# A change to a kernel

A Trainium2 kernel in raw Bass. Each change is traced through the code before it is run; then its result is given, and at the end why.

## The inputs

The reference program's inputs, by name, type and shape:

~~~text
x: float32 [1, 128, 256]
ctx_1024: float32 [1, 12544, 256]
mask_BxS2_bk1: bool [1, 12544]
mask_BxS2_ff1: float32 [1, 12544]
mask_BxSxS2_ik1: int32 [1, 128, 12544]
L0_xattn_w_kv: float32 [256, 2048]
L0_xattn_w_q: float32 [256, 1024]
L0_xattn_w_out1: float32 [1024, 256]
L0_xattn_w_out2: float32 [256, 256]
L0_xattn_gamma: float32 [256]
L0_attn_decay_logit: float32 []
L0_attn_out_scale: float32 []
L0_attn_q_scale: float32 [256]
L0_attn_k_scale: float32 [256]
L0_ffn_router_w: float32 [16, 256]
L0_ffn_router_bias: float32 [16]
L0_ffn_bank_mag: float32 [16, 256, 512]
L0_ffn_bank_freq: float32 [16, 256, 512]
L0_ffn_bank_phase: float32 [16, 512]
L0_ffn_bank_down: float32 [16, 512, 256]
L0_ffn_norm_w: float32 [256]
L1_xattn_Wq: float32 [256, 512]
L1_xattn_Wkv: float32 [256, 1024]
L1_xattn_Wo: float32 [512, 256]
L1_xattn_ln_x_g: float32 [256]
L1_xattn_ln_x_b: float32 [256]
L1_xattn_ln_l_g: float32 [256]
L1_xattn_ln_l_b: float32 [256]
L1_xattn_ln_o_g: float32 [256]
L1_xattn_ln_o_b: float32 [256]
L1_attn_ln_g: float32 [256]
L1_attn_ln_b: float32 [256]
L1_attn_mh_g: float32 [8, 64]
L1_attn_mh_b: float32 [8, 64]
L1_attn_W_up_l: float32 [512, 256]
L1_attn_b_up_l: float32 [512]
L1_attn_W_up_r: float32 [512, 256]
L1_attn_b_up_r: float32 [512]
L1_attn_W_down: float32 [256, 512]
L1_attn_b_down: float32 [256]
L1_attn_conv_w: float32 [4]
L1_attn_conv_b: float32 []
L1_attn_W_skip: float32 [512, 512]
L1_attn_b_skip: float32 [512]
L1_attn_W_i: float32 [8, 512]
L1_attn_b_i: float32 [8]
L1_attn_W_f: float32 [8, 512]
L1_attn_b_f: float32 [8]
L1_attn_W_o: float32 [512, 512]
L1_attn_b_o: float32 [512]
L1_attn_W_q: float32 [512, 512]
L1_attn_b_q: float32 [512]
L1_attn_W_k: float32 [512, 512]
L1_attn_b_k: float32 [512]
L1_attn_W_v: float32 [512, 512]
L1_attn_b_v: float32 [512]
L1_ffn_wr: float32 [256]
L1_ffn_br: float32 []
L1_ffn_W1: float32 [8, 256, 1024]
L1_ffn_b1: float32 [8, 1024]
L1_ffn_W2: float32 [8, 1024, 256]
L1_ffn_b2: float32 [8, 256]
L2_xattn_wq: float32 [256, 256]
L2_xattn_wk: float32 [256, 256]
L2_xattn_wv: float32 [256, 256]
L2_xattn_ln_gamma: float32 [256]
L2_xattn_ln_beta: float32 [256]
L2_xattn_dense_w: float32 [256, 256]
L2_xattn_dense_b: float32 [256]
L2_attn_W_qkv: float32 [256, 768]
L2_attn_W_o: float32 [256, 256]
L2_ffn_gate_w: float32 [8, 256]
L2_ffn_fc1_w: float32 [8, 1024, 256]
L2_ffn_fc1_b: float32 [8, 1, 1024]
L2_ffn_fc2_w: float32 [8, 1024, 256]
L2_ffn_fc2_b: float32 [8, 1, 256]
L3_attn_Wq: float32 [256, 256]
L3_attn_bq: float32 [256]
L3_attn_Wk: float32 [256, 256]
L3_attn_bk: float32 [256]
L3_attn_Wv: float32 [256, 256]
L3_attn_bv: float32 [256]
L3_attn_Wo: float32 [256, 256]
L3_attn_bo: float32 [256]
L3_ffn_g_info: float32 [12, 2, 256]
L3_ffn_W_qkv: float32 [256, 768]
L3_ffn_W_proj: float32 [256, 256]
L3_ffn_b_proj: float32 [256]
~~~

## The kernel

This version passes the check below. Parts that the changes do not touch are left out, as marked.

~~~python
from contextlib import ExitStack
import concourse.bass as bass
from concourse import mybir
ALU = mybir.AluOpType
ACT = mybir.ActivationFunctionType
AX = mybir.AxisListType
F32 = mybir.dt.float32
I32 = mybir.dt.int32
F32R = mybir.dt.float32r
T = 128
D = 256
DC = D // 128
S2 = 12544
CH = 896
CT = CH // 128
HALF = CH // 2
NCH = S2 // CH
ARENA = 51200
FAR = -2.0 ** 100
NEG = 954.0 * 2 ** 20
AHEAD = 8192
SOON = 4 * CH + 3 * DC * 512
SMALL = 2 * DC * D + 3 * D + 4 * DC * D
# ... lines 24 to 29 stand in the diff
    def __enter__(self):
        self.ctx.__enter__()
        self.arena = self.ctx.enter_context(self.nc.sbuf_tensor(f"{self.name}_sbuf", [128, self.arena_size], F32))
        if self.fast:
            self.fast_arena = self.ctx.enter_context(self.nc.sbuf_tensor(f"{self.name}_fast", [128, self.fast], F32R))
        self.psum = self.ctx.enter_context(self.nc.psum_tensor(f"{self.name}_psum", [128, 8, 512], F32))
        self.used = self.banks = self.used_fast = 0
# ... lines 37 to 44 stand in the diff
        for d in shape[1:]:
            n *= d
        if dt == F32R:
            assert self.used_fast + n <= self.fast, f"{self.name}: no room for {name}"
            v = self.fast_arena[0:shape[0], self.used_fast:self.used_fast + n]
            self.used_fast += n
        else:
            assert self.used + n <= self.arena_size, f"{self.name}: no room for {name}"
            v = self.arena[0:shape[0], self.used:self.used + n]
            self.used += n
            if dt != F32:
                v = v.bitcast(dt)
        names = "abcd"[:len(shape) - 1]
        if len(names) > 1:
            v = v.rearrange(f"p ({' '.join(names)}) -> p {' '.join(names)}", **dict(zip(names, shape[1:])))
        return v
    def ps(self, name, banks=1):
        at = self.banks
        self.banks += banks
        assert self.banks <= 8, f"{self.name}: no bank for {name}"
        return self.psum[:, at, :] if banks == 1 else self.psum[:, at:at + banks, :]
    def sem(self, name):
        if name not in self.sems:
            self.sems[name] = self.nc.alloc_semaphore(f"{self.name}_{name}")
        return self.sems[name]
    def hand_on(self, A, *names):
        for name in names:
            A["sems"][name] = self.nc.alloc_semaphore(f"{self.name}_ahead_{name}")
    def take_over(self, A, *names):
        for name in names:
            self.sems[name] = A["sems"].pop(name)
    def block(self):
        self.region = self.nc.Block()
        return self.region.__enter__()
def head_start(eng, s, *names):
    for name in names:
        eng.sem_inc(s.sem(name), 1)
def linker(eng, sem, base=0):
    count = [0]
    def link(ins):
        count[0] += 1
        ins.then_inc(sem, 1)
        eng.wait_ge(sem, base + count[0])
    link.count = count
    return link
def dve_moments(dve, link, src, st, mv, eps, done):
    link(dve.bn_stats(st, src))
    link(dve.bn_aggr(mv[:, 0:2], st))
    dve.tensor_scalar(mv[:, 1:2], mv[:, 1:2], eps, None, ALU.add).then_inc(done, 1)
def dve_rsqrt(dve, link, r, root, var):
    link(dve.reciprocal(r, root))
    link(dve.tensor_tensor(root, r, r, ALU.mult))
    link(dve.tensor_tensor(root, root, var, ALU.mult))
    link(dve.tensor_scalar(root, root, -0.5, 1.5, ALU.mult, ALU.add))
    link(dve.tensor_tensor(r, r, root, ALU.mult))
def dve_rescale(dve, link, dst, src, mv, var, std, done):
    half, r = mv[:, 3:4], mv[:, 2:3]
    dve.wait_ge(var, 1)
    link(dve.tensor_scalar(half, mv[:, 1:2], -0.5, None, ALU.mult))
    dve.wait_ge(std, 1)
    link(dve.reciprocal(r, r))
    link(dve.tensor_scalar(half, half, r, r, ALU.mult, ALU.mult))
    link(dve.scalar_tensor_tensor(out=r, in0=half, scalar=1.5, in1=r, op0=ALU.add, op1=ALU.mult))
    dve.tensor_scalar(dst, src, mv[:, 0:1], r, ALU.subtract, ALU.mult).then_inc(done, 1)
    dve.wait_ge(done, 1)
class NormX:
    def __init__(self, s, x, ident, ps):
        self.s, self.x, self.ident, self.ps = s, x, ident, ps
        self.st, self.mv = s.sb("x_st", [128, 6]), s.sb("x_mv", [128, 4])
        self.xn, self.xnT = s.sb("xn", [128, D]), s.sb("xnT", [128, DC, T])
    def dve(self, dve, link):
        s = self.s
        dve_moments(dve, link, self.x[:, :], self.st[:, :], self.mv, 1e-5, s.sem("x_var"))
        dve_rescale(dve, link, self.xn[:, :], self.x[:, :], self.mv, s.sem("x_var"), s.sem("x_std"), s.sem("xn"))
        dve.wait_ge(s.sem("xnT_ps"), 1)
        dve.tensor_copy(self.xnT[:, :, :], self.ps[:, 0:D].rearrange("p (c t) -> p c t", c=DC)).then_inc(s.sem("xnT"), 1)
    def act(self, act):
        s = self.s
        act.wait_ge(s.sem("x_var"), 1)
        act.activation(self.mv[:, 2:3], self.mv[:, 1:2], ACT.Sqrt).then_inc(s.sem("x_std"), 1)
# ... lines 125 to 132 left out
def finish(eng, ins, sem, n=1):
# ... lines 134 to 147 left out
class FirstParts:
# ... lines 149 to 151 left out
    def sp(self, sp):
        A = self.A
        raw, mean, rstd, weights = first_parts(A)
        sp.dma_start(raw, A["ctxT"][:, :, 0:CH]).then_inc(A["sems"]["raw_in"], 16)
        for name, dst in (("mean", mean), ("rstd", rstd)):
            sp.dma_start(dst, A["ctx_" + name][0:CH].partition_broadcast(128)).then_inc(A["sems"][name + "_in"], 16)
        for name, dst in zip(("wq", "wk", "wv"), weights):
            sp.dma_start(dst, A["L1_xattn_" + name]).then_inc(A["sems"][name + "_in"], 16)
class ProjectedAttention:
# ... lines 161 to 230 left out
        self.before = {use: uses[i - 2] for i, use in enumerate(uses) if i >= 2}
# ... lines 232 to 394 left out
    def pe_values(self, pe, m):
# ... lines 396 to 407 left out
        mm.then_inc(s.sem("values"), 1)
# ... lines 409 to 453 left out
    def act_group(self, act, use):
# ... lines 455 to 463 left out
        self.wait(act, "values", 4 * (u - 1))
# ... lines 465 to 477 left out
    def act_turned(self, act, m, a):
# ... lines 479 to 482 left out
        self.wait(act, "values", m - 1)
# ... lines 484 to 530 left out
        dve.memset(self.acc[:, :, :], 0.0).then_inc(s.sem("cleared"), 1)
        dve.memset(self.l[:, :], 0.0).then_inc(s.sem("cleared"), 1)
        dve.memset(self.far[:, :], -FAR).then_inc(s.sem("cleared"), 1)
        if self.mask_dram is None:
            dve.memset(self.bias[:, :, :], 0.0).then_inc(s.sem("cleared"), 1)
        dve.wait_ge(s.sem("cleared"), 4 if self.mask_dram is None else 3)
# ... lines 537 to 576 left out
    def dve_turned(self, dve, m, a):
        s = self.s
        i, n = 2 * m + a, m // self.P
        if self.tiles(n) > 4:
# ... lines 581 to 583 left out
            self.wait(dve, "values", m - 1)
            dve.tensor_copy(self.pT[:, i % 4, 4:CT, :], cols(self.turned_banks(m, a)[1], CT - 4)).then_inc(s.sem(f"ptb{a}"), 1)
    def dve_out(self, dve, m):
        s = self.s
        dve.wait_ge(s.sem("values"), m + 1)
# ... lines 589 to 678 left out
        pool.wait_ge(s.sem("cleared"), 3)
# ... lines 680 to 907 left out
def stage_l0_xattn(nc, A, x, ident):
    H = 16
    with Stage(nc, "l0x", fast=2 * (2 * DC * CH + 2 * DC * H * 64 + H // 2 * T + 2 * CH + DC * 512)) as s:
# ... lines 911 to 970 left out
def stage_l1_xattn(nc, A, x, ident):
    H = 8
    with Stage(nc, "l1x", fast=2 * (2 * DC * CH + 2 * DC * H * 64 + H // 2 * T + 2 * CH + DC * T), held=SOON) as s:
# ... lines 974 to 1030 left out
def stage_l2_xattn(nc, A, x, ident):
    with Stage(nc, "l2x", held=KEYS + SMALL) as s:
# ... lines 1033 to 1079 left out
        def _(dve):
# ... lines 1081 to 1097 left out
            num = ps_c[:, 0:DC * 136].rearrange("p (c e) -> p c e", c=DC)
            link(dve.tensor_scalar(den[:, :, :], num[:, :, 128:136], 1e-6, None, ALU.add))
            link(dve.reciprocal(den[:, :, :], den[:, :, :]))
            for c in range(DC):
                dve.tensor_tensor(att[:, c * 128:(c + 1) * 128].rearrange("p (h e) -> p h e", h=8),
                                         num[:, c, 0:128].rearrange("p (h e) -> p h e", h=8),
# ... lines 1104 to 1119 left out
class SmallWeights:
# ... lines 1121 to 1123 left out
    def sp(self, sp):
        A = self.A
        wq, wd, g, b, bd, qkv, out = small_weights(A)
        for name, dst, src in (("wq_in", wq, "L2_xattn_wq"), ("wd_in", wd, "L2_xattn_dense_w")):
            sp.dma_start(dst, A[src]).then_inc(A["sems"][name], 16)
        for name, dst, src in (("g_in", g, "L2_xattn_ln_gamma"), ("b_in", b, "L2_xattn_ln_beta"), ("bd_in", bd, "L2_xattn_dense_b")):
            sp.dma_start(dst, A[src].partition_broadcast(128)).then_inc(A["sems"][name], 16)
        for name, dst, src in (("w_qkv_in", qkv, "L2_attn_W_qkv"), ("w_out_in", out, "L2_attn_W_o")):
            sp.dma_start(dst, A[src]).then_inc(A["sems"][name], 16)
class LastKeys:
# ... lines 1134 to 1138 left out
    def act_keys(self, act, g):
        A = self.A
        for part, b in (("ctx_high", 0), ("ctx_low", 1), ("ctx_high", 2)):
            act.dma_start(self.kst[g][b:128:4, :].bitcast(F32), A[part][32 * g:32 * g + 32, :]).then_inc(A["sems"][f"k_in{g}"], 16)
# ... lines 1143 to 1159 left out
def stage_l3_xattn(nc, A, x, ident):
# ... lines 1161 to 1180 left out
    with Stage(nc, "l3x", fast=fast, held=HELD) as s:
# ... lines 1182 to 1219 left out
        before = {use: uses[i - 3] for i, use in enumerate(uses) if i >= 3}
# ... lines 1221 to 1226 left out
        def _(sp):
# ... lines 1228 to 1232 left out
            def values(q):
                g, seg = divmod(q, NS)
                wait(sp, "v", q - 1)
                sp.dma_start(v_in[:, q % 2, :, :, :].rearrange("p t a e -> p (t a e)"),
                             A["ctx_pairs"][:, g, seg * SEG * 32:(seg + 1) * SEG * 32]).then_inc(s.sem(f"v_in{q % 2}"), 16)
            values(0)
            values(1)
            for seg in range(NS):
                keys(1, seg)
            for q in range(P * NS):
                if q + 2 < P * NS:
                    values(q + 2)
# ... lines 1245 to 1248 left out
        def _(pe):
# ... lines 1250 to 1288 left out
            def values(i, u):
                pe.wait_ge(s.sem("v"), u // 7 + 1)
                pe.wait_ge(s.sem("p"), u + 1)
                if u == first[i]:
                    wait(pe, "outT", i)
                for h in range(2):
                    for a in range(2):
                        c = 2 * h + a
                        mm = pe.matmul(ps_o[32 * c:32 * c + 32, 0:T], v[:, u // 7 % 2, u % 7 * 2 + h, a, :], p[:, u % R, h, a, :],
                                       start=(u == first[i]), stop=(u == first[i + 1] - 1))
                mm.then_inc(s.sem("values"), 1)
# ... lines 1300 to 1308 left out
            for i, groups, ends in phases:
# ... lines 1310 to 1317 left out
                if last is not None:
                    for u in last[1]:
                        values(last[0], u)
                due, last = last[0] if last is not None and last[2] else None, (i, groups, ends)
            for u in last[1]:
                values(last[0], u)
            turn(last[0])
        @block.scalar
        def _(act):
# ... lines 1327 to 1330 left out
            act.wait_ge(s.sem("cleared"), 3)
# ... lines 1332 to 1336 left out
            for i, groups, ends in phases:
                for u in groups:
                    act.wait_ge(s.sem("tiles"), u + 1)
                    wait(act, "values", u - R + 1)
# ... lines 1341 to 1346 left out
        def _(pool):
            pool.memset(wide[:, :, :, :, :], 0.0).then_inc(s.sem("cleared"), 1)
            pool.memset(qs[:, :, :, :].bitcast(F32), 0.0).then_inc(s.sem("cleared"), 1)
            pool.memset(qb[:, :, :, :].bitcast(F32), 0.0).then_inc(s.sem("cleared"), 1)
# ... lines 1351 to 1367 left out
            def copy(q):
                pool.wait_ge(s.sem(f"v_in{q % 2}"), (q // 2 + 1) * 16)
                wait(pool, "values", (q - 1) * 7)
# ... lines 1371 to 1382 left out
        def _(dve):
# ... lines 1384 to 1390 left out
            dve.wait_ge(s.sem("cleared"), 1)
# ... lines 1392 to 1408 left out
                dve.wait_ge(s.sem("cleared"), 3)
# ... lines 1410 to 1427 left out
            def out(i):
                dve.wait_ge(s.sem("values"), first[i + 1])
# ... lines 1430 to 1455 left out
def stage_l0_attn(nc, A, x, ident):
    with Stage(nc, "l0a") as s:
# ... lines 1458 to 1653 left out
def stage_l2_attn(nc, A, x, ident):
    with Stage(nc, "l2a", held=KEYS + SMALL) as s:
# ... lines 1656 to 1756 left out
def stage_l3_attn(nc, A, x, ident):
    with Stage(nc, "l3a") as s:
# ... lines 1759 to 1794 left out
def stage_l3_ffn(nc, A, x, ident):
    REG = 5
    R = 16 * REG
    with Stage(nc, "l3f") as s:
# ... lines 1799 to 1827 left out
        def _(pe):
# ... lines 1829 to 1854 left out
            def values(c):
                pe.wait_ge(s.sem("pT"), 2 * c + 2)
                pv.pe(pe, c, lambda h: pT[:, h, :], (lambda h: p2T[:, REG * h:REG * h + REG], REG))
# ... lines 1858 to 1863 left out
            values(0)
            turned(3)
            values(1)
# ... lines 1867 to 1991 left out
class FirstExperts:
# ... lines 1993 to 1996 left out
    def sp(self, sp):
        A = self.A
        for j in range(2):
            sp.dma_start(self.w1[:, j, :, :], A[self.prefix + "W1"][j:j + 1, :, :, :]).then_inc(A["sems"][f"w1_in{j}"], 16)
            sp.dma_start(self.w2[:, j, :, :], A[self.prefix + "W2"][j:j + 1, :, :, :]).then_inc(A["sems"][f"w2_in{j}"], 16)
# ... lines 2002 to 2084 left out
def stage_l1_ffn(nc, A, x, ident):
    with Stage(nc, "l1f", held=KEYS + SMALL) as s:
# ... lines 2087 to 2127 left out
def stage_l2_ffn(nc, A, x, ident):
    E = 8
    CAP = 2 * -(-T // E)
    with Stage(nc, "l2f", held=HELD) as s:
# ... lines 2132 to 2187 left out
def stage_l0_ffn(nc, A, x, ident):
# ... lines 2189 to 2195 left out
    with Stage(nc, "l0f", held=SOON) as s:
# ... lines 2197 to 2410 left out
def stage_l1_attn(nc, A, x, ident):
    H, HD, I = 8, 64, 512
# ... lines 2413 to 2416 left out
    with Stage(nc, "mls", held=AHEAD) as s:
# ... lines 2418 to 2567 left out
        def _(dve):
# ... lines 2569 to 2649 left out
            for g in range(2):
                dve.wait_ge(s.sem("num_ps"), g + 1)
                num = P[g][:, 0:260].rearrange("p (h e) -> p h e", h=4)
                gs = slice(4 * g, 4 * g + 4)
                link(dve.tensor_tensor(den[:, gs], den[:, gs], num[:, :, 64], ALU.add))
                link(dve.tensor_scalar(den[:, gs], den[:, gs], 1.0, None, ALU.max))
                link(dve.reciprocal(den[:, gs], den[:, gs]))
                link(dve.tensor_tensor(hh[:, g * 256:(g + 1) * 256].rearrange("p (h e) -> p h e", h=4), num[:, :, 0:64],
# ... lines 2658 to 2699 left out
    out["L0_attn_out_scale"] = i["L0_attn_out_scale"].reshape(1)
    out["L0_attn_q_scale"] = i["L0_attn_q_scale"].reshape(DC, 128).T
    out["L0_attn_k_scale"] = i["L0_attn_k_scale"].reshape(DC, 128).T
    out["L2_attn_W_qkv"] = chunked(i["L2_attn_W_qkv"])
    out["L2_attn_W_o"] = chunked(i["L2_attn_W_o"])
    out["L3_attn_W_qkv"] = chunked(np.concatenate([i["L3_attn_W" + n].T for n in "qkv"], 1))
    out["L3_attn_b_qkv"] = np.concatenate([i["L3_attn_b" + n] for n in "qkv"])
    out["L3_attn_Wo"] = chunked(i["L3_attn_Wo"].T)
    out["L3_attn_bo"] = i["L3_attn_bo"]
    w = i["L3_ffn_W_qkv"]
    out["L3_ffn_W_kqv"] = chunked(np.concatenate([w[:, D:2 * D], w[:, :D], w[:, 2 * D:]], 1))
    out["L3_ffn_guide"] = i["L3_ffn_g_info"][0, 0]
    out["L3_ffn_W_proj"] = chunked(i["L3_ffn_W_proj"])
    out["L3_ffn_b_proj"] = i["L3_ffn_b_proj"]
    for p, w1, b1, w2, b2 in (("L1_ffn_", i["L1_ffn_W1"], i["L1_ffn_b1"], i["L1_ffn_W2"], i["L1_ffn_b2"]),
                              ("L2_ffn_", i["L2_ffn_fc1_w"].transpose(0, 2, 1), i["L2_ffn_fc1_b"][:, 0],
                               i["L2_ffn_fc2_w"], i["L2_ffn_fc2_b"][:, 0])):
        out[p + "W1"] = np.stack([chunked(w) for w in w1])
        out[p + "W2"] = np.stack([chunked(w) for w in w2])
        out[p + "b1"] = b1.reshape(-1, 128).T
        out[p + "b2"] = b2
    out["L1_ffn_wr"] = i["L1_ffn_wr"].reshape(DC, 128).T
    out["L1_ffn_br"] = i["L1_ffn_br"].reshape(1)
    out["L2_ffn_gate_w"] = chunked(i["L2_ffn_gate_w"].T)
    out["L0_ffn_router_w"] = chunked(i["L0_ffn_router_w"].T)
    out["L0_ffn_bank_phase"] = np.ascontiguousarray(i["L0_ffn_bank_phase"].reshape(16, 4, 128).transpose(2, 0, 1))
    for n in ("router_bias", "norm_w"):
        out["L0_ffn_" + n] = i["L0_ffn_" + n]
    for n in ("mag", "freq", "down"):
        out["L0_ffn_bank_" + n] = np.stack([chunked(w) for w in i["L0_ffn_bank_" + n]])
    p = "L1_attn_"
    out[p + "W_up"] = chunked(np.concatenate([i[p + "W_up_l"].T, i[p + "W_up_r"].T], 1))
    for n in ("skip", "q", "k", "v", "o", "down"):
        out[p + "W_" + n] = chunked(i[p + "W_" + n].T)
    out[p + "W_if"] = chunked(np.concatenate([i[p + "W_i"].T, i[p + "W_f"].T], 1))
    for n in ("ln_g", "ln_b", "b_up_l", "b_up_r", "b_skip", "b_v", "b_o", "mh_g", "mh_b", "b_down", "conv_w", "conv_b"):
        out[p + n] = i[p + n].reshape(-1)
    out[p + "b_qk"] = np.stack([i[p + "b_q"].reshape(-1, 128).T, i[p + "b_k"].reshape(-1, 128).T], 1)
    out[p + "b_if"] = np.stack([i[p + "b_i"], i[p + "b_f"]], 1)
def stage_load(nc, A, x, ident):
    with Stage(nc, "load") as s:
        block = s.block()
        @block.sync
        def _(sp):
            sp.dma_start(x[:, :], A["x"]).then_inc(s.sem("x_in"), 16)
            sp.wait_ge(s.sem("x_in"), 16)
        @block.gpsimd
        def _(pool):
            pool.memset(ident[:, :], 0.0).then_inc(s.sem("zero"), 1)
            pool.wait_ge(s.sem("zero"), 1)
            pool.affine_select(out=ident[:, :], in_=ident[:, :], compare_op=ALU.not_equal, fill=1.0, base=0,
                               pattern=[[-1, 128]], channel_multiplier=1).then_inc(s.sem("ident"), 1)
            pool.wait_ge(s.sem("ident"), 1)
            hm = A["head_mask"]
            pool.memset(hm[:, :], 1.0).then_inc(s.sem("ones"), 1)
            pool.wait_ge(s.sem("ones"), 1)
            pool.affine_select(out=hm[:, :], in_=hm[:, :], compare_op=ALU.is_ge, fill=0.0, base=0,
                               pattern=[[-16, 8]], channel_multiplier=1).then_inc(s.sem("from"), 1)
            pool.wait_ge(s.sem("from"), 1)
            pool.affine_select(out=hm[:, :], in_=hm[:, :], compare_op=ALU.is_ge, fill=0.0, base=15,
                               pattern=[[16, 8]], channel_multiplier=-1).then_inc(s.sem("head_mask"), 1)
            pool.wait_ge(s.sem("head_mask"), 1)
            cm = A["causal"]
            pool.memset(cm[:, :], 1.0).then_inc(s.sem("ones2"), 1)
            pool.wait_ge(s.sem("ones2"), 1)
            pool.affine_select(out=cm[:, :], in_=cm[:, :], compare_op=ALU.is_ge, fill=0.0, base=0,
                               pattern=[[1, 128]], channel_multiplier=-1).then_inc(s.sem("causal"), 1)
            pool.iota(A["iota16"][:, :], [[1, 16]], base=0, channel_multiplier=0,
                      allow_small_or_imprecise_dtypes=True).then_inc(s.sem("iota16"), 1)
            pool.memset(A["ones"][:, :], 1.0).then_inc(s.sem("ones3"), 1)
            pool.wait_ge(s.sem("causal"), 1)
            pool.wait_ge(s.sem("iota16"), 1)
            pool.wait_ge(s.sem("ones3"), 1)
def stage_store(nc, A, x, ident):
    with Stage(nc, "store") as s:
        block = s.block()
        @block.sync
        def _(sp):
            sp.dma_start(A["out"], x[:, :]).then_inc(s.sem("x_out"), 16)
            sp.wait_ge(s.sem("x_out"), 16)
# ... lines 2780 to 2785 stand in the diff
        A["head_mask"] = ctx.enter_context(nc.sbuf_tensor("head_mask", [128, 8], F32))
        A["causal"] = ctx.enter_context(nc.sbuf_tensor("causal", [128, 128], F32))
        A["iota16"] = ctx.enter_context(nc.sbuf_tensor("iota16", [128, 16], F32))
        A["ones"] = ctx.enter_context(nc.sbuf_tensor("ones", [128, 128], F32))
        A["kv_sum"] = ctx.enter_context(nc.sbuf_tensor("kv_sum", [128, DC, 129], F32))
        A["att_order"] = nc.dram_tensor("att_order", (16, T, 16), F32, kind="Internal").ap()
        A["ctx_high"] = nc.dram_tensor("ctx_high", (D, S2), F32, kind="Internal").ap()
        A["ctx_low"] = nc.dram_tensor("ctx_low", (D, S2), F32, kind="Internal").ap()
        A["ctx_mean"] = nc.dram_tensor("ctx_mean", (S2,), F32, kind="Internal").ap()
        A["ctx_rstd"] = nc.dram_tensor("ctx_rstd", (S2,), F32, kind="Internal").ap()
        soon, held, small = ExitStack(), ExitStack(), ExitStack()
        for stage in [stage_load, *stages, stage_store]:
            if stage is stage_l0_ffn:
                A["soon"], A["sems"] = soon.enter_context(nc.sbuf_tensor("soon", [128, SOON], F32)), {}
            if stage is stage_l1_attn:
                soon.close()
                A["ahead"], A["sems"] = held.enter_context(nc.sbuf_tensor("ahead", [128, AHEAD], F32)), {}
            if stage is stage_l1_ffn:
                A["kst"] = [held.enter_context(nc.sbuf_tensor("last_keys0", [128, S2], F32R))]
                A["key_bias"] = held.enter_context(nc.sbuf_tensor("key_bias", [128, S2], F32R))
                A["small"] = small.enter_context(nc.sbuf_tensor("small", [128, SMALL], F32))
            if stage is stage_l2_ffn:
                small.close()
                A["kst"].append(held.enter_context(nc.sbuf_tensor("last_keys1", [128, S2], F32R)))
# ... lines 2810 to 2815 stand in the diff
    return np.ascontiguousarray(a.reshape(-1, p, a.shape[-1]).transpose(1, 0, 2))
def layouts(i):
    import numpy as np
    i = {k: np.asarray(v) for k, v in i.items()}
    ctx = i["ctx_1024"][0]
    out = {"x": i["x"][0], "ctx_rows": chunked(ctx), "ctxT": chunked(ctx.T)}
    out["ctx_pairs"] = ctx.reshape(-1, 128, 8, 32).transpose(1, 2, 0, 3).reshape(128, 8, -1)
    w = i["L0_xattn_w_kv"]
    out["L0_xattn_wq"] = chunked(i["L0_xattn_w_q"])
    out["L0_xattn_wk"] = chunked(w[:, :1024])
    out["L0_xattn_wv"] = chunked(w[:, 1024:])
    out["L0_xattn_wo"] = chunked(i["L0_xattn_w_out1"])
    out["L0_xattn_w_out2"] = chunked(i["L0_xattn_w_out2"])
    out["L0_xattn_gamma"] = i["L0_xattn_gamma"]
    more_layouts(i, out)
    return {k: np.ascontiguousarray(v) for k, v in out.items()}
def kernel(**inputs):
    import numpy as np
    import concourse.bacc as bacc
    from concourse.bass_utils import run_bass_kernel_spmd
    nc = bacc.Bacc("TRN2", target_bir_lowering=False, num_devices=1)
    arrays, A = {}, {}
    for name, a in layouts(inputs).items():
        arrays[f"in_{name}"] = a
        A[name] = nc.dram_tensor(f"in_{name}", a.shape, mybir.dt.from_np(a.dtype), kind="ExternalInput").ap()
    A["out"] = nc.dram_tensor("out_0", (T, D), F32, kind="ExternalOutput").ap()
    program(nc, A, STAGES)
    r = run_bass_kernel_spmd(nc, [arrays], core_ids=[0])
    return r.results[0]["out_0"].reshape(1, T, D)
~~~

## The check

Each version is built for the chip and then run in the instruction-level simulator with its race detector on. The run must end, and the outputs must be finite and agree with the reference within bounds. A version can fail by a data race, a semaphore race, a deadlock, NaN or inf, wrong values, a read of memory that it has not written, or a refusal by the build. The simulator fills memory that was never written with NaN and refuses most reads of bytes that still belong to an earlier tile. The race detector takes semaphore waits and drains, with what follows from them, as order. Queue order serves between TensorE's matmuls and transposes, except in the row-tile case below; on another engine it does not order a compute instruction's write after an earlier compute instruction's read, whatever the distance. It also counts as data races, when nothing orders them, two engines on one PSUM bank and 32-partition quadrant, reads included; two matmuls from different row tiles of one tiling mode into one bank and quadrant; and two Pool instructions in which different Q7 cores both read or both write the same 16 partitions, the cores being counted from each operand's start partition. A wait on an engine's compute instruction covers its earlier compute instructions. Most reads of SBUF or PSUM bytes last written under another tensor's name are refused, padding included.

## Change 1, to the kernel above

~~~diff
--- before.py
+++ after.py
@@ -24,6 +24,7 @@
 KEYS = AHEAD + 2 * S2
 HELD = AHEAD + 3 * S2
 class Stage:
+    resting = []
     def __init__(self, nc, name, fast=0, held=0):
         self.fast, self.arena_size = fast, ARENA - fast - held
         self.nc, self.name, self.ctx, self.sems = nc, name, ExitStack(), {}
@@ -37,8 +38,11 @@
         return self
     def __exit__(self, *e):
         self.region.__exit__(*e)
+        for sem in Stage.resting:
+            self.nc.release_semaphore(sem)
+        numbers = sorted(sem.num for sem in self.sems.values())
         self.nc.clear_and_free_semaphores(list(self.sems.values()))
-        self.nc.all_engine_barrier()
+        Stage.resting = [self.nc.alloc_semaphore(f"{self.name}_rests_{n}", num=n) for n in numbers]
         return self.ctx.__exit__(*e)
     def sb(self, name, shape, dt=F32):
         n = 1
@@ -2780,6 +2784,7 @@
 STAGES = [stage_l0_xattn, stage_l0_attn, stage_l0_ffn, stage_l1_xattn, stage_l1_attn, stage_l1_ffn,
           stage_l2_xattn, stage_l2_attn, stage_l2_ffn, stage_l3_xattn, stage_l3_attn, stage_l3_ffn]
 def program(nc, A, stages):
+    Stage.resting = []
     with ExitStack() as ctx:
         x = ctx.enter_context(nc.sbuf_tensor("x", [T, D], F32))
         ident = ctx.enter_context(nc.sbuf_tensor("ident", [128, 128], F32))
@@ -2810,6 +2815,7 @@
             stage(nc, A, x, ident)
             if stage is stage_l3_xattn:
                 held.close()
+        nc.all_engine_barrier()
 def chunked(a, p=128):
     import numpy as np
     a = np.asarray(a)
~~~

### Trace

1. The diff in order.
   - `Stage` gains a class list `resting`.
   - `__exit__` first releases the previous `resting` handles, notes the numbers in `self.sems`, clears and frees those semaphores, loses `self.nc.all_engine_barrier()`, and re-allocates the same numbers as `{name}_rests_{n}`.
   - `program` resets `Stage.resting = []` at its start.
   - `program` gains one `nc.all_engine_barrier()` after the stage loop.
   - No tensor, bank, shape or index changes.

2. The removed barrier stood after the clear. It kept an engine in the next stage from incrementing or waiting on a number before that number's clear. Does a next-stage increment now meet a pending clear? Take stage_load with numbers L and l0_xattn with numbers X. At load's exit, L is cleared, freed and at once taken again by number. X is allocated by `s.sem(...)` while L is held, so X and L are disjoint. An engine that enters l0_xattn early touches X only.

3. First reuse of L: at l0_xattn's exit the order is `self.region.__exit__`, release L, clear X, hold X. Stage l0_attn may then draw from L. L's clear was issued before l0_xattn's block, and that block's end lies between the clear and any L increment. X's clear may still be pending while l0_attn runs, but X is held. The same pattern holds at a middle trip: l2_xattn's numbers rest through l2_attn and return for l2_ffn. It holds on the last trip too: l3_ffn's numbers rest through stage_store, and nothing allocates after the store.

4. Does a block's end order all engines? The code of `Block` is not printed. In the passing version the clear comes directly after `self.region.__exit__`, with no other barrier before it. Waits on SP, PE, Act and DVE such as `sp.wait_ge(s.sem("x_in"), 16)` would be unordered with the clear if the exit did not join the engines, and that version passes the race detector. The join therefore precedes the clear, and it also puts the clear of two stages back before the next use. The clearing engine reaches the join only after its clear.

5. Memory between stages: stage_load ends with SP waiting for `x_in`, and Pool for `causal`, `iota16` and `ones3`. The first readers of `x` and `ident` come after the block join. Was the removed barrier the only thing ordering an arena write in stage N+1 after an access in stage N? The join of step 4 precedes it and has to cover the outstanding waits and increments. The clear touches no SBUF or PSUM. The remaining doubt is whether the exit also covers the completion of engine instructions that no semaphore awaits. A join that made clears safe after `.then_inc` instructions has to cover their completion.

6. Semaphores handed ahead: `hand_on` allocates directly into `A["sems"]`, outside `self.sems`, so the giving stage neither clears nor parks them. They are drawn while the previous stage's numbers rest, so no pending clear hits them. `take_over` pops them into `self.sems`, and the consuming stage clears and parks them once. An ahead DMA may be in flight across a stage's clear, but its number is not in that list. The resets `A["sems"] = {}` change no ownership of numbers in `Stage.sems`.

7. Double holding: can a number be in `resting` and in the new `numbers` at once? Release happens only at exit, after the stage has allocated everything, so the sets are disjoint. The new reservation by `num=n` follows the free in `clear_and_free_semaphores`, so each number is available. Names carry the stage name and number, and each stage runs once, so they do not repeat. A second `program` call begins with an empty list, so no handle of an old `nc` is released.

8. Capacity: peak use becomes two adjacent stages plus the handed ones. The Trainium skill gives 256 semaphores per NeuronCore and says that some are reserved by the runtime. The stage counts cannot be formed, since most stage bodies are left out; the printed names suggest tens per stage. A refusal for lack of semaphores stays possible but is not shown. Whether `release_semaphore`, `sem.num` and `num=` behave as used is not printed either.

9. The end: stage_store waits for `x_out` at 16, then its clear is issued, and the new barrier follows once inside the `with ExitStack()`. None of the stages' semaphores is used after the final clear.

10. The riskiest new access is an engine's first semaphore use in stage N+1 while stage N's clear is pending. The held `_rests_` numbers close it, and the join at the end of N+1 closes reuse in N+2. The residual risk is the semaphore supply, then an unseen property of the block exit. The forecast is a pass.

Verdict before the run: it passes the check (chance of passing: 80 in 100).

### Result

The version passed the check. It also gave the right result on a Trainium2 chip.

## Why change 1 passed

A near version failed with a semaphore race:

~~~text
SemaphoreRace: SP (I-23018) increments semaphore 100:l0a_dl_in from 0 to 16 but is not ordered after Pool (I-23014), which cleared it: on hardware the increment may land before that and be discarded.
~~~

From that version to this one:

~~~diff
--- before.py
+++ after.py
@@ -25,5 +25,5 @@
 HELD = AHEAD + 3 * S2
 class Stage:
-    finished = []
+    resting = []
     def __init__(self, nc, name, fast=0, held=0):
         self.fast, self.arena_size = fast, ARENA - fast - held
@@ -39,7 +39,9 @@
     def __exit__(self, *e):
         self.region.__exit__(*e)
-        if Stage.finished:
-            self.nc.clear_and_free_semaphores(Stage.finished)
-        Stage.finished = list(self.sems.values())
+        for sem in Stage.resting:
+            self.nc.release_semaphore(sem)
+        numbers = sorted(sem.num for sem in self.sems.values())
+        self.nc.clear_and_free_semaphores(list(self.sems.values()))
+        Stage.resting = [self.nc.alloc_semaphore(f"{self.name}_rests_{n}", num=n) for n in numbers]
         return self.ctx.__exit__(*e)
     def sb(self, name, shape, dt=F32):
@@ -2783,5 +2785,5 @@
           stage_l2_xattn, stage_l2_attn, stage_l2_ffn, stage_l3_xattn, stage_l3_attn, stage_l3_ffn]
 def program(nc, A, stages):
-    Stage.finished = []
+    Stage.resting = []
     with ExitStack() as ctx:
         x = ctx.enter_context(nc.sbuf_tensor("x", [T, D], F32))
@@ -2814,5 +2816,4 @@
             if stage is stage_l3_xattn:
                 held.close()
-        nc.clear_and_free_semaphores(Stage.finished)
         nc.all_engine_barrier()
 def chunked(a, p=128):
~~~

The easiest break was reuse of a number: with the barrier after the clear gone, an engine may enter the next stage while the clear is still pending. The new line `Stage.resting = [self.nc.alloc_semaphore(f"{self.name}_rests_{n}", num=n) for n in numbers]` takes the freed numbers straight back, so the next stage cannot draw them. They are released only after that next stage's `self.region.__exit__(*e)`. Its join comes after the old clear in the clearing engine's stream and before any new use two stages later.

The near version shows what this prevents. At l0x's exit it ran `self.nc.clear_and_free_semaphores(Stage.finished)`, which cleared the previous stage's list and freed it at once. Stage l0a could then draw number 100 as `l0a_dl_in`. Pool (I-23014) cleared it, and SP (I-23018) incremented it from 0 to 16, with no join between them. Delaying the clear by a stage was useless, because clear and reuse stayed adjacent; this version delays the reuse instead.

The rule comes from the message: an increment not ordered after a clear may land first and be discarded. That the block exit joins the engines is not printed. It is inferred from the passing kernel, which clears directly after it.

The trace in hindsight. The forecast was right. Steps 2 and 3 decided it: the next stage draws other numbers, and a block end separates each clear from the reuse. Steps 4 and 5 inferred the join from the unprinted `Block` exit, and step 8 left the semaphore supply open because the stage bodies are left out. The simulator pass settles that the build had enough numbers, that `release_semaphore` and `num=n` work as used, and that the race detector finds the clears and stage-to-stage memory accesses ordered. The separate chip run gave the right result for this version. The near version was not run on a chip as far as is shown, so its lost increment there rests on the message.

To carry over. When a barrier after a semaphore clear is removed, check for each number that its next increment or wait under any name is ordered after its clear, for example by an all-engine join between them. Delaying the clear does not help if the number is freed and reused right after it.
